# A change to a kernel

A Trainium2 kernel in raw Bass. Each change is traced through the code before it is run; then its result is given, and at the end why.

## The inputs

From the reference program:

~~~python
kernel_name = 'mk_decoder_preln_d1_seqx_r8_6795c0'
~~~

The reference program's inputs, by name, type and shape:

~~~text
x: float32 [128, 64, 128]
ctx_1024: float32 [128, 64, 128]
mask_BxS2_if1: int32 [128, 64]
L0_attn_Wq: float32 [128, 128]
L0_attn_Wk: float32 [128, 128]
L0_attn_Wv: float32 [128, 128]
L0_attn_Wo: float32 [128, 128]
L0_ffn_ln_scale: float32 [128]
L0_ffn_ln_bias: float32 [128]
L0_ffn_gate_w: float32 [8, 128]
L0_ffn_Wg: float32 [8, 128, 256]
L0_ffn_Wu: float32 [8, 128, 256]
L0_ffn_Wd: float32 [8, 256, 128]
L0_ffn_sWg: float32 [128, 256]
L0_ffn_sWu: float32 [128, 256]
L0_ffn_sWd: float32 [256, 128]
~~~

## The kernel

This version passes the check below. Parts that the changes do not touch are left out, as marked.

~~~python
import numpy as np
import concourse.bass as bass
from concourse import mybir
from contextlib import ExitStack
F32 = mybir.dt.float32
BF16 = mybir.dt.bfloat16
I32 = mybir.dt.int32
ALU = mybir.AluOpType
ACT = mybir.ActivationFunctionType
AX = mybir.AxisListType.X
P = 128
SEQS, T, D = 128, 64, 128
TOKENS = SEQS * T
H, DH = 16, 8
HALF = DH // 2
TILES = TOKENS // P
GT = 4
GROUPS = TILES // GT
GS = GT * P // T
GN = GT * P
R, C = 8, 2
E9 = DH + 1
BEHIND = 4
RING = 4
E, INTER, TOP = 8, 256, 2
CH = INTER // P
LN_EPS, DEN_EPS, TOP_EPS = 1e-5, 1e-6, 1e-5
SCALE = DH ** -0.5
# ... lines 29 to 32 left out
ROW = D + 2
NOWHERE = 1 << 20
# ... lines 35 to 45 stand in the diff
CONST_AT = dict(zip(CONST, np.cumsum([0, *CONST.values()])[:-1].tolist()))
CONST_N = sum(CONST.values())
def shape_constants():
    c = np.zeros((P, CONST_N), np.float32)
# ... lines 50 to 60 left out
    part("order")[:] = np.arange(E, 0, -1)[None, :]
    part("before")[:] = p[:, None] < p[None, :]
    part("region")[:] = np.arange(E)[None, :] * REGION
    n = np.arange(GT * TOP)
    part("place")[:] = p[:, None] + (n // TOP * P + n % TOP * TOKENS)[None, :]
# ... lines 66 to 79 stand in the diff
        def sb(name, shape, dt=F32):
            return stack.enter_context(nc.sbuf_tensor(name, shape, dt))
        banks = [stack.enter_context(nc.psum_tensor(f"bank{n}", [P, 512], F32)) for n in range(8)]
        A_S, A_O, FRONT0, B_S, B_T, B_O, FRONT1 = 0, 1, 2, (3, 4), 5, 6, 7
# ... lines 84 to 87 left out
        wqkvT = sb("wqkvT", [P, 3 * D])
        woT = sb("woT", [P, D])
        gateT = sb("gateT", [P, E])
        gate_sum = sb("gate_sum", [P, 2, E])
# ... lines 92 to 100 stand in the diff
        def const(name):
            return con[:, CONST_AT[name]:CONST_AT[name] + CONST[name]]
        ident, causal, cos, sin, row, halves, order = (
            const(n) for n in ("ident", "causal", "cos", "sin", "row", "half", "order"))
        a_stat = sb("a_stat", [P, GT, 6])
        a_mv = sb("a_mv", [P, GT, 2])
        a_rs = sb("a_rs", [P, GT])
        a_xn = sb("a_xn", [P, GT, D])
        a_xnT = sb("a_xnT", [P, GN])
        qk = sb("qk", [P, GT * 2 * D])
# ... lines 111 to 122 left out
        b_stat = sb("b_stat", [P, GT, 6])
        b_mv = sb("b_mv", [P, GT, 2])
        b_rs = sb("b_rs", [P, GT])
        b_xn = sb("b_xn", [P, GT, D])
        ctxP = sb("ctxP", [P, GT, D])
        ctxD = sb("ctxD", [P, GS, D])
        maskB = sb("maskB", [P, GN], I32)
        ctxT = sb("ctxT", [P, 2, GN])
        bias_row = sb("bias_row", [1, 2, GN], BF16)
# ... lines 132 to 139 stand in the diff
        b_y = sb("b_y", [P, 2, D])
        c_stat = sb("c_stat", [P, GT, 6])
        c_mv = sb("c_mv", [P, GT, 2])
        c_rs = sb("c_rs", [P, GT])
        c_stat2 = sb("c_stat2", [P, GT, 6])
        c_mv2 = sb("c_mv2", [P, GT, 2])
        c_rs2 = sb("c_rs2", [P, GT])
        c_row = sb("c_row", [P, 2, GT, TOP, ROW])
# ... lines 148 to 180 left out
        f_sg, f_h, f_hT = (room[:, n * 3 * INTER:(n + 1) * 3 * INTER].rearrange("p (m i) -> p m i", i=INTER)
                           for room, n in ((qk[:, :], 0), (rot[:, :], 0), (Am[:, :, :].rearrange("p m n -> p (m n)"), 0)))
        f_y = sb("f_y", [P, UNROLL, D])
        y_in = Cblk[:, :, :, :, :, :, :].rearrange("p m b r c q e -> p (m b r c q e)")
        y_in2 = Kblk[:, :, :, :].rearrange("p m r n -> p (m r n)")
# ... lines 186 to 193 stand in the diff
            s_up s_si s_hd s_dn s_ac
            f_in0 f_in1 f_in2 f_in3 f_in4 f_xT_ps f_xTd f_up f_si f_hd f_hT_ps f_hTd f_dn f_yd f_tick f_out0 f_out1 f_out2 f_out3 f_out4
            y_ld0 y_ld1 y_ld2 y_ld3 y_ad y_sum y_st""".split()
        S = {n: stack.enter_context(nc.semaphore(n)) for n in names}
# ... lines 198 to 207 left out
        def group(i):
# ... lines 209 to 220 stand in the diff
        def shared_slots(eng, up, down):
# ... lines 222 to 224 left out
            with eng.Fori(2, GROUPS - 1, 2) as i:
# ... lines 226 to 244 left out
        def _(sp):
            sp.dma_start(con[:, :], consts).then_inc(S["con_in"], 16)
            for n, w in enumerate((wq, wk, wv, wo)):
                sp.dma_start(a_xn[:, n, :], w).then_inc(S["w_in"], 16)
            sp.dma_start(X[:, 0:GT, :], tok[:, 0:GT, :]).then_inc(S["x_in0"], 16)
# ... lines 250 to 256 stand in the diff
                for half in range(2):
                    sp.dma_start(ctxD[half * T:(half + 1) * T, :, :],
                                 ctx_v[:, bass.ds(j * GS, GS), :]).then_inc(S["b_in"], 16)
                sp.dma_start(maskB[:, :], mask[bass.ds(j * GS, GS), :].rearrange("b k -> (b k)")
                             .rearrange("(o n) -> o n", o=1).to_broadcast([P, GN])).then_inc(S["b_in"], 16)
# ... lines 262 to 266 left out
            sp.wait_ge(S["set_d"], 1)
# ... lines 268 to 270 left out
            with sp.Fori(1, GROUPS) as j:
                sp.wait_ge(S["con_in"], 16)
                sp.wait_ge(S["b_cT_ps"], j)
                sp.wait_ge(S["b_cb"], 4 * j)
                sp.wait_ge(S["b_bi"], j)
                sp.wait_ge(S["b_cTd"], j)
                load_ctx(j)
            sp.wait_ge(S["a_s"], GS * GROUPS)
            sp.wait_ge(S["b_s"], GS * GROUPS)
# ... lines 280 to 290 left out
            for m in range(2):
                sp.wait_ge(c_sc[m], 16 * GT * TOP * (GROUPS // 2))
# ... lines 293 to 312 left out
            for i in range(Y_RING, GROUPS):
                sp.wait_ge(S["y_sum"], i - Y_RING + 1)
                load_mixed(i, i % Y_RING)
            sp.wait_ge(S["y_st"], 16 * GROUPS)
# ... lines 317 to 323 stand in the diff
            pe.wait_ge(S["set_z"], SET_ZERO)
            pe.wait_ge(S["set_d"], SET_DVE)
# ... lines 326 to 328 left out
            pe.wait_ge(S["set_cp"], 3)
# ... lines 330 to 337 stand in the diff
                ins.then_inc(S["a_xnT_ps"], 1)
            def a_project(f, h):
                if on(h):
                    pe.wait_ge(S["b_cTd"], h + 1)
                elif f >= 1:
# ... lines 343 to 350 left out
            def a_project_v(f):
                pe.wait_ge(S["a_qkd"], 2 * f + 1)
                for b in range(GS):
                    for c in range(C):
                        ins = pe.matmul(banks[FRONT1][c * T:(c + 1) * T, b * T:(b + 1) * T],
                                        a_xnT[:, b * T:(b + 1) * T],
                                        wqkvT[:, 2 * D + c * T:2 * D + (c + 1) * T], start=True, stop=True)
                ins.then_inc(S["a_v_ps"], 1)
            def a_qk_T(f, h, c):
# ... lines 360 to 362 left out
                else:
                    pe.wait_ge(S["a_vd"], C * f + C)
# ... lines 365 to 370 left out
                elif on(h):
                    pe.wait_ge(S["a_yTd"], h + 1)
# ... lines 373 to 375 left out
            def a_scores(a, k, par):
                pe.wait_ge(S["a_qb"], GS * a + k + 1)
                if k == 0:
                    pe.wait_ge(S["a_kcd"], C * a + C)
                if not (isinstance(a, int) and a == 0 and k == 0):
                    pe.wait_ge(S["a_am"], GS * a + k)
                pe.matmul(banks[A_S][:, :], Kc[:, par, k, :, :].rearrange("p c n -> p (c n)"),
                          Qblk[:, k % RING, :, :], start=True, stop=True).then_inc(S["a_s"], 1)
            def a_values(a, k, par):
# ... lines 385 to 387 left out
                elif k == 0:
                    pe.wait_ge(S["a_vd"], C * a + C)
# ... lines 390 to 392 left out
                for r in range(R):
                    at = t % 2 * H * E9 + r * C * E9
                    ins = pe.matmul(banks[A_O][s * T:(s + 1) * T, at:at + C * E9], Am[:, k % 2, r * T:(r + 1) * T],
                                    Vblk[:, par, k, r, :, :].rearrange("p c e -> p (c e)"), start=True, stop=True)
                ins.then_inc(S["a_av"], 1)
            def a_out_T(h, f, d):
                pe.wait_ge(S["a_yd"], GT * h + GT)
# ... lines 400 to 406 stand in the diff
            def a_out(h, f):
                if on(f):
                    pe.wait_ge(S["a_vd"], C * f + C)
                else:
                    pe.wait_ge(S["b_cTd"], h + 1)
                pe.wait_ge(S["a_yTd"], h + 1)
                for t in range(GT):
                    ins = pe.matmul(banks[FRONT1][:, t * D:(t + 1) * D], a_yT[:, t * P:(t + 1) * P], woT[:, :],
                                    start=True, stop=True)
                ins.then_inc(S["a_o"], 1)
            def b_ctx_T(h, a):
                pe.wait_ge(S["b_in"], B_LOADS * 16 * (h + 1))
                if not isinstance(h, int) or h >= 1:
                    pe.wait_ge(S["b_qcd"], C * h)
                else:
                    pe.wait_ge(S["a_qTd"], a + 1)
                for b in range(GS // 2):
                    ins = pe.transpose(banks[FRONT1][:, b * P:(b + 1) * P], ctxP[:, b, :], ident)
                ins.then_inc(S["b_cT_ps"], 1)
            def b_norm_T(h, f):
                pe.wait_ge(S["b_xnd"], GT * h + GT)
                if on(f):
                    pe.wait_ge(S["a_qTd"], f + 1)
                for t in range(GT):
                    ins = pe.transpose(banks[FRONT1][:, t * P:(t + 1) * P], b_xn[:, t, :], ident)
                ins.then_inc(S["b_qT_ps"], 1)
            def b_scores(b, k, par):
                pe.wait_ge(S["b_kb"], GS * b + k + 1)
                if k == 0:
                    pe.wait_ge(S["b_qcd"], C * b + C)
                    pe.wait_ge(S["b_bi"], b + 1)
                if not (isinstance(b, int) and b == 0 and k < 2):
                    pe.wait_ge(S["b_e"], GS * b + k - 1)
                bank = banks[B_S[k % 2]]
                pe.matmul(bank[:, :], Qc[:, par, k, :, :].rearrange("p c n -> p (c n)"), Kblk[:, k % RING, :, :],
                          start=True, stop=False)
# ... lines 443 to 460 stand in the diff
            def b_values(b, k, par):
                pe.wait_ge(S["b_eTd"], GS * b + k + 1)
                if k == GS // 2:
                    pe.wait_ge(S["b_x2"], 2 * b + 1)
                elif k == 0:
                    pe.wait_ge(S["b_cb"], 4 * b + 4)
                    if not isinstance(b, int) or b >= 1:
                        pe.wait_ge(S["b_x2"], 2 * b)
                t, s = k // 2, k % 2
                for rp in range(R // 2):
                    for c in range(C):
                        at = t % 2 * H * E9 + (rp * C + c) * 2 * E9
                        ins = pe.matmul(banks[B_O][s * T:(s + 1) * T, at:at + 2 * E9], ExT[:, k % 2, rp, c, :],
                                        Cblk[:, par, k, rp, c, :, :].rearrange("p q e -> p (q e)"),
                                        start=True, stop=True)
# ... lines 476 to 485 stand in the diff
            def c_logits(c, f):
                if on(f):
                    pe.wait_ge(S["a_kcd"], C * f + C)
                pe.wait_ge(S["c_xfTd"], 2 * c + 2)
                for t in range(GT):
# ... lines 491 to 498 stand in the diff
                for t in range(GT - 1):
                    later = GT - 1 - t
                    pe.matmul(bank[:, (t + 1) * E:GT * E], ones[:, :],
                              c_sel[:, t:t + 1, :].to_broadcast([P, later, E]), start=False, stop=False,
                              skip_group_check=True)
                for t in range(GT):
                    ins = pe.matmul(bank[:, GT * E:(GT + 1) * E], ones[:, :], c_sel[:, t, :], start=False,
                                    stop=(t == GT - 1), skip_group_check=True)
                ins.then_inc(S["c_ps"], 1)
            def step(s, par):
# ... lines 509 to 553 stand in the diff
            pe.wait_ge(S["c_read"], GROUPS)
# ... lines 555 to 573 left out
            pe.wait_ge(S["s_ac"], GROUPS)
            pe.wait_ge(S["ffw_in"], (2 + CH) * 16)
            pe.wait_ge(S["t_done"], 1)
            def tile_T(t, u):
# ... lines 578 to 581 left out
                pe.transpose(banks[F_X][:, 0:P], f_x[:, u, 0:D], ident).then_inc(S["f_xT_ps"], 1)
# ... lines 583 to 617 left out
        def _(act):
# ... lines 619 to 626 left out
            def a_norm_evac(f):
                act.wait_ge(S["a_xnT_ps"], f + 1)
                act.copy(a_xnT[:, :], banks[FRONT0][:, :]).then_inc(S["a_xnTd"], 1)
            def a_qk_evac(f):
                if since(f, 1):
                    act.wait_ge(S["a_ph"], f)
                for m, bank in enumerate((FRONT1, FRONT0)):
                    act.wait_ge(S["a_qk_ps"], 2 * f + m + 1)
                    act.copy(qk[:, m * GN:(m + 1) * GN], banks[bank][:, :]).then_inc(S["a_qkd"], 1)
            def a_v_evac(f, par):
                if since(f, 2):
                    act.wait_ge(S["a_av"], GS * (f - 1))
                act.wait_ge(S["a_v_ps"], f + 1)
                for c in range(C):
                    rows = slice(c * T, (c + 1) * T)
                    act.copy(Vblk[rows, par, :, :, c, 0:DH],
                             banks[FRONT1][rows, :].rearrange("p (b r e) -> p b r e", r=R, e=DH))\
                        .then_inc(S["a_vd"], 1)
            def a_exp(f):
                act.wait_ge(S["a_mn"], f + 1)
                act.activation(qk[:, :], qk[:, :], ACT.Exp).then_inc(S["a_ex"], 1)
            def a_qk_T_evac(f, par):
                act.wait_ge(S["a_qT_ps"], f + 1)
                if since(f, 2):
                    act.wait_ge(S["a_qb"], GS * (f - 1))
                    act.wait_ge(S["a_s"], GS * (f - 1))
                act.copy(qT[:, par, :], banks[FRONT1][:, :]).then_inc(S["a_qTd"], 1)
                act.wait_ge(S["a_kT_ps"], f + 1)
                for c in range(C):
                    act.copy(Kc[c * T:(c + 1) * T, par, :, c, :], halves_of(FRONT0, c)).then_inc(S["a_kcd"], 1)
            def a_out_evac(h):
                act.wait_ge(S["a_yT_ps"], h + 1)
                act.copy(a_yT[:, :], banks[FRONT0][:, :]).then_inc(S["a_yTd"], 1)
            def b_norm_evac(h, par):
                act.wait_ge(S["b_qT_ps"], h + 1)
                if since(h, 2):
                    act.wait_ge(S["b_s"], GS * (h - 1))
# ... lines 664 to 677 stand in the diff
                    act.wait_ge(S["c_lg_ps"], c)
                act.copy(c_xfT[:, :], banks[FRONT0][:, :]).then_inc(S["c_xfTd"], 1)
                act.copy(xfT[:, bass.ds(c * GN, GN)], banks[FRONT0][:, :]).then_inc(S["c_xfTd"], 1)
                act.copy(c_row[:, par, :, 1, 0:D], c_row[:, par, :, 0, 0:D]).then_inc(S["c_cp"], 1)
            def c_exp(c):
                act.wait_ge(S["c_lg"], c + 1)
                act.activation(c_p[:, :, :], c_p[:, :, :], ACT.Exp).then_inc(S["c_ex"], 1)
            def step(s, par):
# ... lines 686 to 713 stand in the diff
            def shared(i):
                for c in range(CH):
                    act.wait_ge(S["s_up"], i * CH + c + 1)
                    if since(i, 1):
# ... lines 718 to 722 left out
            act.wait_ge(S["s_ac"], GROUPS)
            def tile_start(t, u):
                n = t * UNROLL + u
                act.wait_ge(S["f_xT_ps"], n + 1)
                act.copy(f_xT[:, THIRD[u], :], banks[F_X][:, 0:P]).then_inc(S["f_xTd"], 1)
                act.wait_ge(S["f_up"], n + 1)
                act.activation(f_sg[:, THIRD[u], :], banks[F_UP[THIRD[u]]][:, 0:INTER], ACT.Silu).then_inc(S["f_si"], 1)
            def tile_end(t, u):
                act.wait_ge(S["f_dn"], t * UNROLL + u + 1)
                act.activation(f_y[:, u, :], banks[F_O][:, 0:D], ACT.Copy, scale=f_x[:, u, D:D + 1]).then_inc(S["f_yd"], 1)
# ... lines 733 to 742 left out
        def _(pool):
# ... lines 744 to 748 left out
            pool.memset(ones[:, :], 1.0).then_inc(S["set_z"], 1)
# ... lines 750 to 765 left out
            def rsqrt(i, rs, s_ve, s_rs):
                pool.wait_ge(s_ve, i + 1)
                pool.tensor_tensor(rs[:, :], rs[:, :], minus_half[:, :], ALU.pow).then_inc(s_rs, 1)
# ... lines 769 to 777 left out
            def b_block(g, k, par):
                if k == 0:
                    pool.wait_ge(S["b_cTd"], g + 1)
                if since(g, 1) or k >= RING:
                    pool.wait_ge(S["b_s"], GS * g + k - RING + 1)
                build(Kblk, ctxT[:, par, :], k).then_inc(S["b_kb"], 1)
            def a_rope(f):
# ... lines 785 to 787 left out
                src = qk[:, :].rearrange("p (n s f) -> p n s f", s=2, f=HALF)
                dst = phi[:, :].rearrange("p (n s f) -> p n s f", s=2, f=HALF)
                for half in range(2):
# ... lines 791 to 803 stand in the diff
            def c_scatter(d, par, t):
                if t == 0:
                    pool.wait_ge(S["c_idxd"], d + 1)
                    pool.wait_ge(S["c_cp"], d + 1)
                    carry_wait(UNROLL)
                for n in range(TOP):
                    pool.indirect_dma_start(routed[:, :], bass.IndirectOffsetOnAxis(ap=c_idx[:, par, t, n:n + 1], axis=0),
# ... lines 811 to 839 stand in the diff
                    return
                t, u = before_tile(t, u)
                pool.wait_ge(S["f_yd"], t * UNROLL + u + 1)
                if since(t, 1):
# ... lines 844 to 851 left out
        def _(dve):
# ... lines 853 to 864 stand in the diff
            dve.wait_ge(S["set_cp"], 3)
            def statistics(i, src, stat, mv, rs, s_st, s_ag, s_ve):
                for t in range(GT):
                    dve.bn_stats(stat[:, t, :], src(t)).then_inc(s_st, 1)
                dve.wait_ge(s_st, GT * i + GT)
                dve.memset(rs[:, :], LN_EPS)
                for t in range(GT):
                    dve.bn_aggr(mv[:, t, :], stat[:, t, :]).then_inc(s_ag, 1)
                dve.wait_ge(s_ag, GT * i + GT)
                dve.tensor_tensor(rs[:, :], rs[:, :], mv[:, :, 1], ALU.add).then_inc(s_ve, 1)
            def normalise(i, src, mv, rs, dst, s_rs, s_xn):
                dve.wait_ge(s_rs, i + 1)
                for t in range(GT):
                    dve.tensor_scalar(dst(t), src(t), mv[:, t, 0:1], rs[:, t:t + 1], ALU.subtract, ALU.mult)\
# ... lines 879 to 897 stand in the diff
                    v = rot[:, :].rearrange("p (n s f) -> p n s f", s=2, f=HALF)[:, :, half, :]
                    w = phi[:, :].rearrange("p (n s f) -> p n s f", s=2, f=HALF)[:, :, half, :]
# ... lines 900 to 906 stand in the diff
                dve.wait_ge(S["a_s"], GS * a + k + 1)
                dve.tensor_tensor(Am[:, k % 2, :].rearrange("p (r n) -> p r n", n=T),
                                  banks[A_S][:, :].rearrange("p (r n) -> p r n", n=T),
                                  causal.rearrange("p (o n) -> p o n", o=1).to_broadcast([P, R, T]), ALU.mult)\
                    .then_inc(S["a_am"], 1)
            def a_divide(g, m):
# ... lines 913 to 920 left out
                for t in range(2):
# ... lines 922 to 924 left out
                    dve.tensor_tensor(dst, src, rec, ALU.mult).then_inc(S["a_yd"], 1)
            def a_residual(h):
                dve.wait_ge(S["a_o"], h + 1)
                xs = X[:, group(h), :]
# ... lines 929 to 936 stand in the diff
            def b_context(h, par):
                dve.wait_ge(S["b_cT_ps"], h + 1)
                if since(h, 2):
                    dve.wait_ge(S["b_s"], GS * (h - 1))
                dve.scalar_tensor_tensor(ctxT[:, par, :], maskB[:, :], 0.0, banks[FRONT1][:, :], ALU.not_equal, ALU.mult)\
                    .then_inc(S["b_cTd"], 1)
                dve.tensor_scalar(bias_row[:, par, :], maskB[0:1, :], 0.0, MASKED, ALU.is_equal, ALU.mult)\
                    .then_inc(S["b_bi"], 1)
            def b_max(b, k):
                dve.wait_ge(S["b_s"], GS * b + k + 1)
# ... lines 947 to 956 stand in the diff
                dve.reciprocal(b_rec[:, :, :], num[:, :, :, DH]).then_inc(S["b_rc"], 1)
                dve.wait_ge(S["b_rc"], 2 * g + m + 1)
                for t in range(2):
                    for c in range(C):
# ... lines 961 to 964 left out
                        ins = dve.tensor_tensor(dst, src, rec, ALU.mult)
                        ins.then_inc(S["b_yd"], 1)
                dve.wait_ge(S["b_yd"], 8 * g + 4 * m + 4)
                xs = X[:, bass.ds(g * GT + 2 * m, 2), :]
# ... lines 969 to 983 stand in the diff
                return v.rearrange("p (o e) -> p o e", o=1).to_broadcast([P, GT, E])
            def c_route(c, par):
# ... lines 986 to 990 left out
                dve.wait_ge(S["c_rsd2"], c + 1)
# ... lines 992 to 999 left out
                dve.tensor_tensor(c_p[:, :, :], c_p[:, :, :], per_token(c_m[:, :]), ALU.subtract).then_inc(S["c_lg"], 1)
# ... lines 1001 to 1023 left out
            def c_index(d, par):
# ... lines 1025 to 1029 left out
                dve.tensor_tensor(c_base[:, :], c_base[:, :], bank[:, GT * E:(GT + 1) * E], ALU.add).then_inc(S["c_read"], 1)
                dve.tensor_tensor(c_hit[:, :, :, :], c_pick[:, :, :, :],
                                  c_pos[:, :, :].rearrange("p (o t) e -> p o t e", o=1).to_broadcast([P, TOP, GT, E]),
                                  ALU.mult).then_inc(S["c_hitd"], 1)
                dve.wait_ge(S["c_hitd"], d + 1)
                dve.tensor_reduce(c_at[:, :, :].rearrange("p t n -> p n t"), c_hit[:, :, :, :], AX, ALU.add)\
                    .then_inc(S["c_atd"], 1)
# ... lines 1037 to 1051 stand in the diff
                        g, m = (b, 0) if k == 5 else (b - 1, 1)
                        if on(g):
# ... lines 1054 to 1073 stand in the diff
            links = [0]
            def link(ins):
# ... lines 1076 to 1078 left out
            dve.wait_ge(S["c_read"], GROUPS)
# ... lines 1080 to 1110 left out
            def hidden(t, u):
                dve.wait_ge(S["f_si"], t * UNROLL + u + 1)
                dve.tensor_tensor(f_h[:, THIRD[u], :], f_sg[:, THIRD[u], :], banks[F_UP[THIRD[u]]][:, INTER:2 * INTER],
                                  ALU.mult).then_inc(S["f_hd"], 1)
# ... lines 1115 to 1133 left out
def kernel(**inputs):
# ... lines 1135 to 1139 left out
    arrays, args = {}, []
    for name in _INS:
# ... lines 1142 to 1150 stand in the diff
    return r.results[0]["block_out"]
~~~

## The check

Each version is built for the chip and then run in the instruction-level simulator with its race detector on. The run must end, and the outputs must be finite and agree with the reference within bounds. A version can fail by a data race, a semaphore race, a deadlock, NaN or inf, wrong values, a read of memory that it has not written, or a refusal by the build. The simulator fills memory that was never written with NaN and refuses most reads of bytes that still belong to an earlier tile.

## Change 1, to the kernel above

~~~diff
--- before.py
+++ after.py
@@ -35,11 +35,10 @@
 UNROLL = 5
 TURNS = TILE_MAX // UNROLL
 THIRD = (0, 1, 2, 0, 1)
-SCATTER_SLOTS = (2, 4, 6, 7)
 TILE_BITS = 7
 C_STEPS = 24
 B_LOADS = 4
-SET_ZERO, SET_DVE = 10, 8
+SET_ZERO, SET_DVE = 10, 6
 Y_RING = 4
 CONST = {"ident": P, "causal": T, "cos": HALF, "sin": HALF, "row": R, "half": C, "order": E, "before": P,
          "region": E, "place": GT * TOP, "upto": E * E, "tile": TILE_MAX}
@@ -66,14 +65,12 @@
     part("upto")[:] = np.tril(np.ones((E, E))).reshape(1, -1)
     part("tile")[:] = np.arange(TILE_MAX)[None, :]
     return c
-def indicator():
-    return np.kron(np.tile(np.eye(R), (2, 1)), np.ones((1, T))).astype(np.float32)
 def on(g):
     return not isinstance(g, int) or 0 <= g < GROUPS
 def since(g, first):
     return not isinstance(g, int) or g >= first
 def decoder_block(nc, x, ctx, mask, wq, wk, wv, wo, ln_scale, ln_bias, gate_w, wg, wu, wd, swg, swu, swd,
-                  consts, ind_in, out):
+                  consts, out):
     routed = nc.dram_tensor("routed", [E * REGION + SPARE * P, ROW], F32, kind="Internal").ap()
     mixed = nc.dram_tensor("mixed", [TOP * TOKENS, D], F32, kind="Internal").ap()
     with ExitStack() as stack:
@@ -92,9 +89,7 @@
         lnp = sb("lnp", [P, 2])
         shared_up_w = sb("shared_up_w", [P, 2, INTER])
         shared_down_w = sb("shared_down_w", [P, CH, D])
-        ind = sb("ind", [2 * R, R * T], BF16)
         ones_row = sb("ones_row", [1, P], BF16)
-        identb = sb("identb", [P, P], BF16)
         before = sb("before", [P, P], BF16)
         ones = sb("ones", [P, P], BF16)
         minus_half = sb("minus_half", [P, GT])
@@ -132,8 +127,7 @@
         Kblk = sb("Kblk", [P, RING, R, T])
         Cblk = sb("Cblk", [P, 2, GS, R // 2, C, 2, E9])
         mx = sb("mx", [P, GS, R])
-        mhl = sb("mhl", [P, GS, 2, R], BF16)
-        mT = sb("mT", [2 * R, 2, P], BF16)
+        shift = sb("shift", [P, GS, R])
         Ex = sb("Ex", [P, 2, R * T])
         ExT = sb("ExT", [P, 2, R // 2, C, T])
         b_rec = sb("b_rec", [P, 2, R * C])
@@ -186,8 +180,8 @@
         names = """w_in x_in0 x_in1 con_in s_in ffw_in set_z set_ps set_cp set_ps2 set_d
             a_st a_ag a_ve a_rsd a_xnd a_xnT_ps a_xnTd a_qk_ps a_qkd a_v_ps a_vd a_r2 a_r1 a_rt a_mn a_ex a_ph
             a_qT_ps a_qTd a_kT_ps a_kcd a_qb a_s a_am a_av a_dn a_rc a_yd a_yT_ps a_yTd a_o a_x1
-            b_st b_ag b_ve b_rsd b_xnd b_qT_ps b_qcd b_in b_cT_ps b_cTd b_bi b_kb b_cb b_s b_mx b_mh b_ml b_mT_ps
-            b_mTd b_sh b_e b_eT_ps b_eTd b_av b_rc b_yd b_x2
+            b_st b_ag b_ve b_rsd b_xnd b_qT_ps b_qcd b_in b_cT_ps b_cTd b_bi b_kb b_cb b_s b_mx b_mh
+            b_e b_eT_ps b_eTd b_av b_rc b_yd b_x2
             c_st c_ag c_ve c_rsd c_xf c_cp c_st2 c_ag2 c_ve2 c_rsd2 c_xfT_ps c_xfTd c_lg_ps c_ch c_lg c_ex c_seld
             c_ps c_posd c_hitd c_atd c_read c_idxd c_sc0 c_sc1
             t_ch t_done t_spare t_padded
@@ -209,12 +203,12 @@
             return bass.ds(i * GT, GT)
         def steps(eng, step):
             first, last = BEHIND + 2, GROUPS - 2
-            for s in range(-1, first):
+            for s in range(-2, first):
                 step(s, s % 2)
-            with eng.Fori(first, last, 2) as s:
+            with eng.Fori(first, last - 1, 2) as s:
                 step(s, 0)
                 step(s + 1, 1)
-            for s in range(last, GROUPS + BEHIND):
+            for s in range(last, GROUPS + BEHIND + 1):
                 step(s, s % 2)
         def slot_of(g, k):
             return (g, k) if 0 <= k < GS else (g - 1, k + GS) if k < 0 else (g + 1, k - GS)
@@ -250,7 +244,6 @@
             sp.dma_start(b_xn[0:E, 0, :], gate_w).then_inc(S["w_in"], 16)
             sp.dma_start(lnp[:, 0:1], ln_scale.rearrange("(d a) -> d a", a=1)).then_inc(S["w_in"], 16)
             sp.dma_start(lnp[:, 1:2], ln_bias.rearrange("(d a) -> d a", a=1)).then_inc(S["w_in"], 16)
-            sp.dma_start(qk[0:2 * R, 0:R * T], ind_in).then_inc(S["w_in"], 16)
             sp.dma_start(X[:, GT:TILES, :], tok[:, GT:TILES, :]).then_inc(S["x_in1"], 16)
             def load_ctx(j):
                 sp.dma_start(ctxP[:, :, :], ctx_p[:, group(j), :]).then_inc(S["b_in"], 16)
@@ -317,7 +310,7 @@
         @block.tensor
         def _(pe):
             pe.wait_ge(S["con_in"], 16)
-            pe.wait_ge(S["w_in"], 8 * 16)
+            pe.wait_ge(S["w_in"], 7 * 16)
             for n in range(4):
                 pe.transpose(banks[0][:, n * D:(n + 1) * D], a_xn[:, n, :], ident)
             pe.transpose(banks[1][:, 0:E], b_xn[0:E, 0, :], ident[0:E, 0:E]).then_inc(S["set_ps"], 1)
@@ -330,8 +323,8 @@
             def a_norm_T(f, d):
                 pe.wait_ge(S["a_xnd"], GT * f + GT)
                 if on(d):
-                    pe.wait_ge(S["c_read"], d + 1)
-                elif not isinstance(f, int) or f >= 1:
+                    pe.wait_ge(S["c_lg"], d + 1)
+                elif since(f, 1):
                     pe.wait_ge(S["a_kcd"], C * f)
                 for t in range(GT):
                     ins = pe.transpose(banks[FRONT0][:, t * P:(t + 1) * P], a_xn[:, t, :], ident)
@@ -400,7 +393,7 @@
                 if on(f):
                     pe.wait_ge(S["a_qkd"], 2 * f + 2)
                 elif on(d):
-                    pe.wait_ge(S["c_read"], d + 1)
+                    pe.wait_ge(S["c_lg"], d + 1)
                 for t in range(GT):
                     ins = pe.transpose(banks[FRONT0][:, t * P:(t + 1) * P], a_y[:, t, :], ident)
                 ins.then_inc(S["a_yT_ps"], 1)
@@ -443,18 +436,10 @@
                 keys = bias_row[0:1, par, k * T:(k + 1) * T].rearrange("p (o n) -> p o n", o=1)\
                     .to_broadcast([1, R, T])
                 pe.matmul(bank[:, :], ones_row[0:1, :], keys, start=False, stop=True).then_inc(S["b_s"], 1)
-            def b_max_T(b, k):
-                pe.wait_ge(S["b_ml"], GS * b + k + 1)
-                if not (isinstance(b, int) and b == 0 and k == 0):
-                    pe.wait_ge(S["b_eTd"], GS * b + k)
-                pe.transpose(banks[B_T][0:2 * R, 0:T].bitcast(BF16), mhl[:, k, :, :].rearrange("p a r -> p (a r)"),
-                             identb[:, :]).then_inc(S["b_mT_ps"], 1)
-            def b_shift(b, k):
-                pe.wait_ge(S["b_mTd"], GS * b + k + 1)
-                pe.matmul(banks[B_S[k % 2]][:, :], mT[:, k % 2, :], ind[:, :], start=False, stop=True,
-                          skip_group_check=True).then_inc(S["b_sh"], 1)
             def b_probs_T(b, k):
                 pe.wait_ge(S["b_e"], GS * b + k + 1)
+                if since(b, 1) or k >= 1:
+                    pe.wait_ge(S["b_eTd"], GS * b + k)
                 for rp in range(R // 2):
                     ins = pe.transpose(banks[B_T][:, rp * P:(rp + 1) * P], Ex[:, k % 2, rp * P:(rp + 1) * P], ident)
                 ins.then_inc(S["b_eT_ps"], 1)
@@ -476,10 +461,10 @@
                 ins.then_inc(S["b_av"], 1)
             def c_norm_T(c, h, d, par):
                 pe.wait_ge(S["c_xf"], GT * c + GT)
-                if on(h):
+                if on(d):
+                    pe.wait_ge(S["c_read"], d + 1)
+                else:
                     pe.wait_ge(S["a_yTd"], h + 1)
-                elif on(d):
-                    pe.wait_ge(S["c_read"], d + 1)
                 for t in range(GT):
                     ins = pe.transpose(banks[FRONT0][:, t * P:(t + 1) * P], c_row[:, par, t, 0, 0:D], ident)
                 ins.then_inc(S["c_xfT_ps"], 1)
@@ -491,8 +476,10 @@
                     ins = pe.matmul(banks[FRONT0][:, t * E:(t + 1) * E], c_xfT[:, t * P:(t + 1) * P], gateT[:, :],
                                     start=True, stop=True)
                 ins.then_inc(S["c_lg_ps"], 1)
-            def c_positions(d):
+            def c_positions(d, h):
                 pe.wait_ge(S["c_seld"], d + 1)
+                if on(h):
+                    pe.wait_ge(S["a_yTd"], h + 1)
                 bank = banks[FRONT0]
                 pe.matmul(bank[:, 0:GT * E], before[:, :], c_sel[:, :, :].rearrange("p t e -> p (t e)"),
                           start=True, stop=False, skip_group_check=True)
@@ -509,45 +496,40 @@
                 f, a, h, b, c, d = s + 1, s, s - 1, s - 2, s - 3, s - BEHIND
                 odd = 1 - par
                 for k in range(GS):
-                    if on(a):
-                        a_scores(a, k, par)
-                    if on(b):
-                        b_scores(b, k, par)
-                    g, n = slot_of(b, k - 1)
-                    if on(g):
-                        b_probs_T(g, n)
-                    g, n = slot_of(a, k - 1)
-                    if on(g):
-                        a_values(g, n, par if k else odd)
-                    if on(b):
-                        b_max_T(b, k)
-                    if k == 0 and on(d):
-                        c_positions(d)
                     if k == 0 and on(h):
                         b_ctx_T(h, a)
+                    if k == 0 and on(f):
+                        a_norm_T(f, d)
                     if k == 1 and on(f):
-                        a_norm_T(f, d)
+                        a_project(f, h)
                     if k == 2 and on(f):
-                        a_project(f, h)
-                    if k == 3 and on(f):
                         a_project_v(f)
+                    if k == 2 and on(h):
+                        a_out_T(h, f, d)
                     if k == 3 and on(h):
-                        a_out_T(h, f, d)
-                    if k == 4 and on(h):
                         a_out(h, f)
+                    if k == 3 and on(d):
+                        c_positions(d, h)
                     if k == 4 and on(c):
                         c_norm_T(c, h, d, odd)
                     if k == 5 and on(f):
                         a_qk_T(f, h, c)
-                    if k == 6 and on(h):
-                        b_norm_T(h, f)
                     if k == 6 and on(c):
                         c_logits(c, f)
-                    g, n = slot_of(b, k - 1)
-                    if on(g):
-                        b_values(g, n, par if k else odd)
+                    if k == 7 and on(h):
+                        b_norm_T(h, f)
                     if on(b):
-                        b_shift(b, k)
+                        b_scores(b, k, par)
+                    last_b, n = slot_of(b, k - 1)
+                    if on(last_b):
+                        b_probs_T(last_b, n)
+                    next_a, m = slot_of(a, k + 1)
+                    if on(next_a):
+                        a_scores(next_a, m, odd if m == 0 else par)
+                    if on(a):
+                        a_values(a, k, par)
+                    if on(last_b):
+                        b_values(last_b, n, par if k else odd)
             steps(pe, step)
             pe.wait_ge(S["s_in"], 3 * 16)
             pe.wait_ge(S["c_xfTd"], 2 * GROUPS)
@@ -664,14 +646,15 @@
                 for c in range(C):
                     act.copy(Qc[c * T:(c + 1) * T, par, :, c, :], halves_of(FRONT1, c)).then_inc(S["b_qcd"], 1)
             def b_exp(b, k):
-                act.wait_ge(S["b_sh"], GS * b + k + 1)
-                act.activation(Ex[:, k % 2, :], banks[B_S[k % 2]][:, :], ACT.Exp, scale=SCALE).then_inc(S["b_e"], 1)
+                act.wait_ge(S["b_mh"], GS * b + k + 1)
+                for r in range(R):
+                    cols = slice(r * T, (r + 1) * T)
+                    ins = act.activation(Ex[:, k % 2, cols], banks[B_S[k % 2]][:, cols], ACT.Exp,
+                                         bias=shift[:, k, r:r + 1], scale=SCALE)
+                ins.then_inc(S["b_e"], 1)
             def b_probs_evac(b, k):
                 act.wait_ge(S["b_eT_ps"], GS * b + k + 1)
                 act.copy(ExT[:, k % 2].rearrange("p r c q -> p (r c q)"), banks[B_T][:, :]).then_inc(S["b_eTd"], 1)
-            def b_max_evac(b, k):
-                act.wait_ge(S["b_mT_ps"], GS * b + k + 1)
-                act.copy(mT[:, k % 2, :], banks[B_T][0:2 * R, 0:T].bitcast(BF16)).then_inc(S["b_mTd"], 1)
             def c_norm_evac(c, par):
                 act.wait_ge(S["c_xfT_ps"], c + 1)
                 if since(c, 1):
@@ -686,28 +669,27 @@
                 f, a, h, b, c, d = s + 1, s, s - 1, s - 2, s - 3, s - BEHIND
                 odd = 1 - par
                 for k in range(GS):
+                    if k == 0 and on(f):
+                        a_norm_evac(f)
+                    if k == 1 and on(f):
+                        a_qk_evac(f)
+                    if k == 2 and on(f):
+                        a_v_evac(f, odd)
+                    if k == 2 and on(h):
+                        a_out_evac(h)
+                    if k == 4 and on(c):
+                        c_norm_evac(c, odd)
+                    if k == 4 and on(f):
+                        a_exp(f)
+                    if k == 5 and on(f):
+                        a_qk_T_evac(f, odd)
+                    if k == 7 and on(h):
+                        b_norm_evac(h, odd)
                     g, n = slot_of(b, k - 1)
                     if on(g):
-                        b_exp(g, n)
                         b_probs_evac(g, n)
                     if on(b):
-                        b_max_evac(b, k)
-                    if k == 1 and on(f):
-                        a_norm_evac(f)
-                    if k == 2 and on(f):
-                        a_qk_evac(f)
-                    if k == 3 and on(f):
-                        a_v_evac(f, odd)
-                    if k == 3 and on(h):
-                        a_out_evac(h)
-                    if k == 4 and on(f):
-                        a_exp(f)
-                    if k == 4 and on(c):
-                        c_norm_evac(c, odd)
-                    if k == 5 and on(f):
-                        a_qk_T_evac(f, odd)
-                    if k == 6 and on(h):
-                        b_norm_evac(h, odd)
+                        b_exp(b, k)
                     if k == 7 and on(c):
                         c_exp(c)
             steps(act, step)
@@ -791,13 +773,12 @@
                     pool.tensor_tensor(dst[:, :, half, :], src[:, :, 1 - half, :],
                                        sin.rearrange("p (o f) -> p o f", o=1).to_broadcast([P, GT * 2 * H, HALF]),
                                        ALU.mult).then_inc(S["a_r2"], 1)
-            def b_context(h, par):
+            def b_context(h, par, c):
                 pool.wait_ge(S["b_in"], B_LOADS * 16 * (h + 1))
                 if since(h, 2):
                     pool.wait_ge(S["b_av"], GS * (h - 1))
                 src = ctxD[:, :, :].rearrange("p b (c r q e) -> p c q b r e", c=C, q=2, e=DH)
-                for c in range(C):
-                    for q in range(2):
+                for q in range(2):
                         mark = halves[:, q:q + 1].rearrange("p (a b o) -> p a b o", a=1, o=1)
                         pool.tensor_tensor(Cblk[:, par, :, :, c, q, 0:DH], src[:, c, q],
                                            mark.to_broadcast([P, GS, R // 2, DH]), ALU.mult).then_inc(S["b_cb"], 1)
@@ -811,29 +792,31 @@
                                             c_row[:, par, t, n, :], None, bounds_check=E * REGION - 1, oob_is_err=False)\
                         .then_inc(c_sc[par], 16)
             def step(s, par):
-                f, a, h, b, c, d = s + 1, s, s - 1, s - 2, s - 3, s - BEHIND
+                e, f, a, h, b, c, d = s + 2, s + 1, s, s - 1, s - 2, s - 3, s - BEHIND
                 odd = 1 - par
                 for k in range(GS):
+                    if k == 3 and on(c):
+                        rsqrt(c, c_rs, S["c_ve"], S["c_rsd"])
+                    if k == 6 and on(h):
+                        rsqrt(h, b_rs, S["b_ve"], S["b_rsd"])
+                    if k == 7 and on(e):
+                        rsqrt(e, a_rs, S["a_ve"], S["a_rsd"])
+                    if k == 7 and on(c):
+                        rsqrt(c, c_rs2, S["c_ve2"], S["c_rsd2"])
                     g, n = slot_of(a, k + 2)
                     if on(g):
                         a_block(g, n, odd if n < 2 else par)
                     g, n = slot_of(b, k + 2)
                     if on(g):
                         b_block(g, n, odd if n < 2 else par)
-                    if k == 0 and on(f):
-                        rsqrt(f, a_rs, S["a_ve"], S["a_rsd"])
-                    if k == 1 and on(h):
-                        b_context(h, odd)
-                    if k == 2 and on(c):
-                        rsqrt(c, c_rs, S["c_ve"], S["c_rsd"])
-                    if k == 3 and on(f):
+                    if k < C and on(h):
+                        b_context(h, odd, k)
+                    if k == 2 and on(f):
                         a_rope(f)
-                    if k == 3 and on(c):
-                        rsqrt(c, c_rs2, S["c_ve2"], S["c_rsd2"])
-                    if k == 5 and on(h):
-                        rsqrt(h, b_rs, S["b_ve"], S["b_rsd"])
-                    if k in SCATTER_SLOTS and on(d):
-                        c_scatter(d, par, SCATTER_SLOTS.index(k))
+                    if k >= 5 and on(d):
+                        c_scatter(d, par, k - 5)
+                    if k == 0 and on(d - 1):
+                        c_scatter(d - 1, odd, 3)
             steps(pool, step)
             def slot(t, u):
                 if is_first(t, u):
@@ -853,12 +836,10 @@
             dve.wait_ge(S["set_z"], 1)
             dve.memset(pad[:, D + 1:D + 2].bitcast(I32), NOWHERE).then_inc(S["set_d"], 1)
             dve.wait_ge(S["con_in"], 16)
-            dve.tensor_copy(identb[:, :], ident).then_inc(S["set_d"], 1)
             dve.tensor_copy(before[:, :], const("before")).then_inc(S["set_d"], 1)
             dve.tensor_copy(c_base[:, :], const("region")).then_inc(S["set_d"], 1)
             dve.tensor_copy(c_place[:, :, :].rearrange("p t n -> p (t n)"), const("place")).then_inc(S["set_d"], 1)
-            dve.wait_ge(S["w_in"], 8 * 16)
-            dve.tensor_copy(ind[:, :], qk[0:2 * R, 0:R * T]).then_inc(S["set_d"], 1)
+            dve.wait_ge(S["w_in"], 7 * 16)
             dve.wait_ge(S["set_ps"], 1)
             dve.tensor_scalar(gateT[:, :], banks[1][:, 0:E], lnp[:, 0:1], None, ALU.mult).then_inc(S["set_d"], 1)
             dve.tensor_scalar(rot[:, P:P + E], banks[1][:, 0:E], lnp[:, 1:2], None, ALU.mult).then_inc(S["set_d"], 1)
@@ -879,19 +860,21 @@
                         .then_inc(s_xn, 1)
             def x_tile(i):
                 return lambda t: X[:, bass.ds(i * GT + t, 1), :].rearrange("p o d -> p (o d)")
-            def a_norm(f):
+            def a_statistics(f):
                 dve.wait_ge(S["x_in0" if isinstance(f, int) and f == 0 else "x_in1"], 16)
                 statistics(f, x_tile(f), a_stat, a_mv, a_rs, S["a_st"], S["a_ag"], S["a_ve"])
+            def a_norm(f):
                 if since(f, 1):
                     dve.wait_ge(S["a_xnT_ps"], f)
                 normalise(f, x_tile(f), a_mv, a_rs, lambda t: a_xn[:, t, :], S["a_rsd"], S["a_xnd"])
-            def a_feature(f):
+            def a_rotate(f):
                 dve.wait_ge(S["a_qkd"], 2 * f + 2)
                 n = GT * 2 * H * 2
                 dve.tensor_tensor(rot[:, :].rearrange("p (n f) -> p n f", f=HALF),
                                   qk[:, :].rearrange("p (n f) -> p n f", f=HALF),
                                   cos.rearrange("p (o f) -> p o f", o=1).to_broadcast([P, n, HALF]), ALU.mult)\
                     .then_inc(S["a_r1"], 1)
+            def a_rotate2(f):
                 dve.wait_ge(S["a_r1"], f + 1)
                 dve.wait_ge(S["a_r2"], 2 * f + 2)
                 for half, op in ((0, ALU.subtract), (1, ALU.add)):
@@ -900,7 +883,7 @@
                     dve.tensor_tensor(v, v, w, op).then_inc(S["a_rt"], 1)
                 dve.wait_ge(S["a_rt"], 2 * f + 2)
                 dve.tensor_scalar(qk[:, :], rot[:, :], 0.0, None, ALU.min).then_inc(S["a_mn"], 1)
-            def a_feature2(f):
+            def a_feature(f):
                 dve.wait_ge(S["a_ex"], f + 1)
                 dve.scalar_tensor_tensor(phi[:, :], rot[:, :], 0.0, qk[:, :], ALU.max, ALU.add).then_inc(S["a_ph"], 1)
             def a_mask(a, k):
@@ -929,8 +912,9 @@
                 dve.tensor_tensor(xs, xs, banks[FRONT1][:, :].rearrange("p (t d) -> p t d", t=GT), ALU.add)\
                     .then_inc(S["a_x1"], 1)
                 dve.wait_ge(S["a_x1"], h + 1)
+            def b_statistics(h):
+                statistics(h, x_tile(h), b_stat, b_mv, b_rs, S["b_st"], S["b_ag"], S["b_ve"])
             def b_norm(h):
-                statistics(h, x_tile(h), b_stat, b_mv, b_rs, S["b_st"], S["b_ag"], S["b_ve"])
                 if since(h, 1):
                     dve.wait_ge(S["b_qT_ps"], h)
                 normalise(h, x_tile(h), b_mv, b_rs, lambda t: b_xn[:, t, :], S["b_rsd"], S["b_xnd"])
@@ -947,10 +931,7 @@
                 dve.tensor_reduce(mx[:, k, :], banks[B_S[k % 2]][:, :].rearrange("p (r n) -> p r n", n=T), AX, ALU.max)\
                     .then_inc(S["b_mx"], 1)
                 dve.wait_ge(S["b_mx"], GS * b + k + 1)
-                dve.tensor_scalar(mhl[:, k, 0, :], mx[:, k, :], -1.0, None, ALU.mult).then_inc(S["b_mh"], 1)
-                dve.wait_ge(S["b_mh"], GS * b + k + 1)
-                dve.scalar_tensor_tensor(mhl[:, k, 1, :], mx[:, k, :], -1.0, mhl[:, k, 0, :], ALU.mult, ALU.subtract)\
-                    .then_inc(S["b_ml"], 1)
+                dve.tensor_scalar(shift[:, k, :], mx[:, k, :], -SCALE, None, ALU.mult).then_inc(S["b_mh"], 1)
             def b_divide(g, m):
                 dve.wait_ge(S["b_av"], GS * g + (m + 1) * (GS // 2))
                 num = banks[B_O][:, 0:2 * H * E9].rearrange("p (t n e) -> p t n e", t=2, e=E9)
@@ -969,15 +950,15 @@
                 dve.tensor_tensor(xs, xs, b_y[:, :, :], ALU.add).then_inc(S["b_x2"], 1)
                 if m == 1:
                     dve.wait_ge(S["b_x2"], 2 * g + 2)
+            def c_statistics(c):
+                statistics(c, x_tile(c), c_stat, c_mv, c_rs, S["c_st"], S["c_ag"], S["c_ve"])
             def c_norm(c, par):
-                statistics(c, x_tile(c), c_stat, c_mv, c_rs, S["c_st"], S["c_ag"], S["c_ve"])
                 if since(c, 2):
                     dve.wait_ge(c_sc[par], 16 * TOP * GT // 2 * (c - par))
-                def xf(t):
-                    return c_row[:, par, t, 0, 0:D]
-                normalise(c, x_tile(c), c_mv, c_rs, xf, S["c_rsd"], S["c_xf"])
+                normalise(c, x_tile(c), c_mv, c_rs, lambda t: c_row[:, par, t, 0, 0:D], S["c_rsd"], S["c_xf"])
+            def c_statistics2(c, par):
                 dve.wait_ge(S["c_xf"], GT * c + GT)
-                statistics(c, xf, c_stat2, c_mv2, c_rs2, S["c_st2"], S["c_ag2"], S["c_ve2"])
+                statistics(c, lambda t: c_row[:, par, t, 0, 0:D], c_stat2, c_mv2, c_rs2, S["c_st2"], S["c_ag2"], S["c_ve2"])
             def per_token(v):
                 return v.rearrange("p (t o) -> p t o", o=1).to_broadcast([P, GT, E])
             def per_expert(v):
@@ -1037,15 +1018,17 @@
                 dve.wait_ge(S["c_atd"], d + 1)
                 dve.tensor_copy(c_idx[:, par, :, :], c_at[:, :, :]).then_inc(S["c_idxd"], 1)
             def step(s, par):
-                f, a, h, b, c, d = s + 1, s, s - 1, s - 2, s - 3, s - BEHIND
+                e, f, a, h, b, c, d = s + 2, s + 1, s, s - 1, s - 2, s - 3, s - BEHIND
                 odd = 1 - par
                 for k in range(GS):
-                    if k % 4 == 1:
-                        g, m = (a, 0) if k == 5 else (a - 1, 1)
+                    if on(a):
+                        a_mask(a, k)
+                    if k % 4 == 0:
+                        g, m = (a, 0) if k else (a - 1, 1)
                         if on(g):
                             a_divide(g, m)
-                    if on(a):
-                        a_mask(a, k)
+                    if k == 4 and on(f):
+                        a_feature(f)
                     if on(b):
                         b_max(b, k)
                     if k % 4 == 1:
@@ -1054,20 +1037,28 @@
                             b_divide(g, m)
                     if k == 0 and on(h):
                         b_context(h, odd)
-                    if k == 0 and on(f):
-                        a_norm(f)
-                    if k == 1 and on(d):
-                        c_index(d, par)
+                    if k == 2 and on(f):
+                        a_rotate(f)
                     if k == 2 and on(c):
+                        c_statistics(c)
+                    if k == 3 and on(f):
+                        a_rotate2(f)
+                    if k == 3 and on(c):
                         c_norm(c, odd)
-                    if k == 3 and on(f):
-                        a_feature(f)
-                    if k == 4 and on(f):
-                        a_feature2(f)
                     if k == 4 and on(h):
                         a_residual(h)
+                    if k == 4 and on(d):
+                        c_index(d, par)
                     if k == 5 and on(h):
+                        b_statistics(h)
+                    if k == 6 and on(h):
                         b_norm(h)
+                    if k == 6 and on(e):
+                        a_statistics(e)
+                    if k == 6 and on(c):
+                        c_statistics2(c, odd)
+                    if k == 7 and on(e):
+                        a_norm(e)
                     if k == 7 and on(c):
                         c_route(c, odd)
             steps(dve, step)
@@ -1142,9 +1133,9 @@
         a = _np.ascontiguousarray(inputs[name])
         arrays[f"in_{name}"] = a
         args.append(nc.dram_tensor(f"in_{name}", a.shape, _mybir.dt.from_np(a.dtype), kind="ExternalInput").ap())
-    for name, a in (("shape_constants", shape_constants()), ("indicator", indicator())):
-        arrays[name] = a
-        args.append(nc.dram_tensor(name, a.shape, _mybir.dt.from_np(a.dtype), kind="ExternalInput").ap())
+    a = shape_constants()
+    arrays["shape_constants"] = a
+    args.append(nc.dram_tensor("shape_constants", a.shape, _mybir.dt.from_np(a.dtype), kind="ExternalInput").ap())
     args.append(nc.dram_tensor("block_out", (SEQS, T, D), _mybir.dt.float32, kind="ExternalOutput").ap())
     decoder_block(nc, *args)
     r = _run(nc, [arrays], core_ids=[0])
~~~

### Trace

1. Hunks in order.
 - Constants: `SCATTER_SLOTS` goes, `SET_DVE` 8→6.
 - `indicator`, `ind`, `identb`, `mhl`, `mT` go; `shift` [P, GS, R] F32 comes.
 - Semaphores `b_ml b_mT_ps b_mTd b_sh` go.
 - `steps`: starts at -2, ends one later, `Fori(first, last - 1, 2)`.
 - Loads: the `ind` load goes, `w_in` target 8*16→7*16.
 - PE: waits on FRONT0 change in `a_norm_T`, `a_out_T`, `c_norm_T`, `c_positions`; `b_max_T`/`b_shift` go; `b_probs_T` gains a `b_eTd` wait; the slot order is new, with `a_scores` one slot ahead.
 - ACT: `b_exp` becomes eight activations with a bias; the slot order is new.
 - Pool: `b_context` split over k = 0, 1; scatters move to 5, 6, 7 and 0; rsqrt slots move.
 - DVE: setup copies go; statistics and rotation split; `c_index` moves from k=1 to k=4.
 - Host: one input fewer.

2. Setup counts. `set_d` keeps pad, before, c_base, c_place, gateT and the rot product: 6, equal to `SET_DVE`. `w_in` keeps four weights, gate_w and two lnp loads: 7. Both agree.

3. `steps`. GROUPS is 64/4 = 16. The static head is s = -2..5, `Fori(6, 13, 2)` gives 6, 8, 10, 12 and so covers 6..13, the tail is 14..20. Parity: -2 % 2 = 0 and 6 is even. At s = 20, d = 16 is off but d-1 = 15 scatters its last tile. Every group gets each stage once.

4. Does `b_exp` read a bank or buffer too early or too late? It waits `b_mh >= GS*b+k+1`, which DVE posts after `mx`, itself waited by `b_mx`. The value is exp(SCALE*in - SCALE*max), the formula the Trainium skill gives for ACTIVATE. `b_scores` waits `b_e >= GS*b+k-1`, that is slot k-2 of the same bank. `shift[:, k]` is rewritten one group later, after a `b_s` that itself followed that group's `b_e`. Closed.

5. `Ex[:, k%2]`: on ACT, `b_probs_evac(k-1)` precedes `b_exp(k)` and waits for transposes k-1, so those of k-2 are finished. B_T: `b_probs_T(k)` now waits `b_eTd >= GS*b+k`, the evacuation of k-1. This replaces the wait removed with `b_max_T`.

6. `a_scores` ahead. At s = -1, k = 7, `slot_of(-1, 8)` = (0, 0), parity `odd` = 0, right for a = 0. It needs `a_kcd` from slot 5 and `a_qb` from Pool slot 6. For a later group it needs `a_am` of mask 7, whose score was issued at slot 6. No cycle there.

7. `b_context` on Pool at k = 0 waits `b_av >= GS*(h-1)`, met by PE's `b_values(b-1, 7)` at the end of slot 0. PE's slot 0 needs `b_kb` and `a_qb` from Pool's previous step, so it does not need the blocked Pool. Four `b_cb` increments per group remain (two q for each of k = 0 and 1).

8. FRONT0's order within a step on PE: `a_norm_T` (slot 0, waits `c_lg`), the FRONT0 part of `a_project` (1), `a_out_T` (2, waits `a_qkd`), `c_positions` (3, waits `a_yTd`), `c_norm_T` (4, waits `c_read >= d+1`), `a_qk_T` (5), `c_logits` (6). As memory ordering, each printed wait covers the previous occupant. The waits inside the omitted lines of `a_qk_T` are not judged.

9. Is that chain satisfiable with the new orders on DVE and ACT? Take slot 4.
 - PE: `c_norm_T(c, h, d, odd)` waits `c_read >= d+1` when `on(d)`.
 - `c_read` is incremented only in `c_index(d)`, on DVE.
 - DVE at k = 4 runs: `a_mask`, `a_divide`, then `if k == 4 and on(f): a_feature(f)`, then `b_max`, `a_residual`, and only then `if k == 4 and on(d): c_index(d, par)`.
 - `a_feature(f)` begins with `dve.wait_ge(S["a_ex"], f + 1)`.
 - `a_ex` comes from ACT's `a_exp(f)`. ACT at k = 4 runs `if k == 4 and on(c): c_norm_evac(c, odd)` first and `a_exp(f)` after it.
 - `c_norm_evac(c)` begins with `act.wait_ge(S["c_xfT_ps"], c + 1)`, which `c_norm_T(c)` posts on PE.

10. Run the first steps by hand. s = 0..2: c is off, so ACT goes straight to `a_exp`. s = 3: c = 0, d = -1. `c_norm_T` takes the else branch and waits `a_yTd >= 3` (h = 2), posted by ACT in slot 2; `c_norm_evac(0)` passes, then `a_exp(4)`. s = 4: f = 5, h = 3, b = 2, c = 1, d = 0. PE waits `c_read >= 1` with the value 0. ACT waits `c_xfT_ps >= 2` with the value 1. DVE waits `a_ex >= 6` with the value 5. `c_index(0)`, the only source of `c_read` = 1, stands behind DVE's wait.

11. Could anything on another queue release one of the three? `a_ex` is posted only by `a_exp`, `c_xfT_ps` only by `c_norm_T`, `c_read` only by `c_index`; Pool and SP post none of them. The queues take instructions in program order: the Trainium skill has ScalarE and VectorE as strict FIFO, and TensorE reorders only weight loads, never matmuls past a wait. Could `c_index(0)` have run at an earlier s? d = 0 occurs at s = 4 alone, and it is called only at k = 4. The cycle therefore has no exit. The old order had `c_index` at k = 1 on DVE, ahead of `a_feature2` at k = 4, and `a_exp` ahead of `c_norm_evac` on ACT; both edges are now reversed.

12. Remaining places, briefly. FRONT1: `b_ctx_T` waits `b_qcd >= C*h`, `a_project` waits `b_cTd`, `a_project_v` waits `a_qkd`, `a_out` waits `a_vd`, `b_norm_T` waits `a_qTd`: each covers the previous reader. On DVE, `a_norm(e)` waits `a_xnT_ps >= e`, posted in slot 0 of that step, so `a_xn` is free; its rsqrt sits at Pool slot 7 after `a_statistics` at slot 6. `c_statistics2` waits `c_xf` from slot 3. Scatter tile 3 goes out at k = 0 of the next step with that step's `odd`, the parity of d-1. No printed fault earlier than s = 4 was found.

13. Weighing: the cycle PE `c_read` → DVE `a_ex` → ACT `c_xfT_ps` → PE is met at s = 4 on every schedule, since it rests on program order alone. No race or bad read seen in the printed lines comes before it. The forecast is that the run stops in step 4 with the engines waiting on each other.

Verdict before the run: it deadlocks (chance of passing: 3 in 100).

### Result

The version deadlocked.

~~~text
DeadlockException: Deadlock detected!
simulate(): machine quiescent with 17 timeline(s) still parked — deadlock:
  Core 0: PE waits for DVE, DVE waits for ACT, ACT waits for PE.
  The program has branches, so an instruction said to be still to come may never run.
  Core 0: PE is stuck at I-1641 (Matmult, kernel.py:469): c_read (Sem187) is 0 and must be >= 1. DVE I-7778 (TensorTensor, kernel.py:1011) would add 1, but comes 6 instructions after I-7767, where DVE is stuck; 9 more instructions would add to it.
  Core 0: DVE is stuck at I-7767 (TensorScalarPtr, kernel.py:888
~~~

## Trying a fix

Steps 9 and 10 found this. The message puts PE at `c_norm_T` with `c_read` 0 against 1, and DVE at I-7767 in `a_feature`, before I-7778 in `c_index`; its text is cut there. The repair must put `c_index` before both `a_feature` and `b_max(b, 4)`.

~~~diff
--- before.py
+++ after.py
@@ -1028,4 +1028,6 @@
                         if on(g):
                             a_divide(g, m)
+                    if k == 4 and on(d):
+                        c_index(d, par)
                     if k == 4 and on(f):
                         a_feature(f)
@@ -1048,6 +1050,4 @@
                     if k == 4 and on(h):
                         a_residual(h)
-                    if k == 4 and on(d):
-                        c_index(d, par)
                     if k == 5 and on(h):
                         b_statistics(h)
~~~

`c_index` needs `c_positions` from PE slot 3, so it can post `c_read` before slot 4's waits. Swapping ACT's two calls alone would leave DVE in `b_max(b, 4)`, whose `b_scores` stands behind `c_norm_T`. Each stage still runs once per group, so no count changes. The printed slots show no other cycle; the risk is a wait in left-out lines or a race that the deadlock hid. Chance of passing: 77 in 100.

The patched version passed the check.

With `c_index` ahead of `a_feature` and `b_max(b, 4)` the check found no deadlock, race or wrong value; the patched version was not run on a chip. The first waits of `c_index` stand in left-out lines, so that they are met in time rests on the run. It cures the fault. `a_feature` and `b_max(b, 4)` now queue behind `c_index`. "The repair must put `c_index` before both" is too strong: `c_norm_T` behind `b_scores` on PE, with `a_exp` ahead of `c_norm_evac` on ACT, also opens both rings by the printed lines (not run).

## Why change 1 failed

The deciding rule comes from the code: on each of the three in-order queues the blocked wait stands ahead of the instruction that another engine of the ring waits for.

Before the change `c_norm_T`, with `h` on, waited for `a_yTd`. PE still waited for `c_read` ahead of it, in `a_norm_T` at slot 1, but DVE had `c_index` at k = 1, ahead of the wait for `a_ex`. The Trainium skill, "Debugging Trainium Hangs", lists unsatisfiable semaphore waits as a hang cause, so a chip would hang too.

The trace in hindsight. The forecast was right, and by the real cause. Steps 9 to 11 decided it, and they hold: the waits, their posters and the values at s = 4. The result agrees with step 11's claim that no other queue posts `c_read`: the one poster that the message names is on DVE, and it counts nine more without naming their queue. Step 8 left the omitted waits of `a_qk_T` unjudged, which the ring does not need. Steps 9 to 11 missed a second, hidden ring: `b_max(b, 4)` also precedes `c_index` and needs `b_scores` behind `c_norm_T` on PE. The patched version has neither ring.

To carry over. When stages move between slots of a software pipeline with one in-order queue per engine, find for each wait, moved or not, the instruction that brings its count, and check what stands ahead of that instruction on its own queue. Follow the chain until it ends or closes, in the first and last steps as well as where all the stages are on.
